# A change to a kernel

A Trainium2 kernel in raw Bass. Each change is traced through the code before it is run; then its result is given, and at the end why.

## The inputs

From the reference program:

~~~python
kernel_name = 'mk_flamingo_gated_d1_seqx_r8_a2ba96'
~~~

The reference program's inputs, by name, type and shape:

~~~text
x: float32 [4, 256, 256]
ctx_1024: float32 [4, 256, 128]
fside_BxSx2_0: float32 [4, 256, 2]
g_xattn: float32 [1]
g_ffn: float32 [1]
L0_xattn_Wq: float32 [256, 256]
L0_xattn_Wkv: float32 [128, 512]
L0_xattn_Wout: float32 [256, 256]
L0_xattn_bout: float32 [256]
L0_ffn_sw1: float32 [2, 256, 176]
L0_ffn_sb1: float32 [2, 176]
L0_ffn_sw2: float32 [2, 176, 256]
L0_ffn_sb2: float32 [2, 256]
L0_ffn_rw1: float32 [32, 256, 176]
L0_ffn_rb1: float32 [32, 176]
L0_ffn_rw2: float32 [32, 176, 256]
L0_ffn_rb2: float32 [32, 256]
L0_ffn_router_w: float32 [256, 32]
L0_ffn_router_b: float32 [32]
~~~

## The kernel

This version passes the check below. Parts that the changes do not touch are left out, as marked.

~~~python
from contextlib import ExitStack
import numpy as np
import concourse.bass as bass
from concourse import mybir
ALU = mybir.AluOpType
ACT = mybir.ActivationFunctionType
AX = mybir.AxisListType
F32 = mybir.dt.float32
F32R = mybir.dt.float32r
BF16 = mybir.dt.bfloat16
U32 = mybir.dt.uint32
I32 = mybir.dt.int32
# ... lines 13 to 18 left out
):
# ... lines 20 to 23 left out
    NT = B * N // P
# ... lines 25 to 38 left out
    TOPK = 6
# ... lines 40 to 43 left out
    X_ID, X_EXP, X_GATE = D, D + 1, D + 1 + TOPK
    ROW = D + 16
    NB = (TOK * TOPK + NE * (P - 1)) // P
# ... lines 47 to 52 left out
    with ExitStack() as keep:
        def sb(name, shape, dt=F32, where=keep):
            return where.enter_context(nc.sbuf_tensor(name, shape, dt))
        def sem(name):
            return keep.enter_context(nc.semaphore(name))
# ... lines 58 to 90 left out
        dif, ex = (sb(n, [P, NT, TOPK]) for n in ("dif", "ex"))
# ... lines 92 to 100 left out
        slot = sb("slot", [P, NT, TOPK], U32)
# ... lines 102 to 111 left out
        probs = [sa(f"probs{i}", [P, TB, GH, N]) for i in range(2)]
        oT = [sa(f"oT{i}", [P, N]) for i in range(2)]
        rden = [sa(f"rden{i}", [P, TB, 2, GH]) for i in range(2)]
        wq_sb = sa("wq_sb", [P, KD, D])
        wkv_sb = sa("wkv_sb", [P, 2 * D])
        ctx_sb = sa("ctx_sb", [P, NT, C])
        pos_sb = sa("pos_sb", [P, NT, 2])
        ang = sa("ang", [P, 2, NT * 4])
        turns = sa("turns", [P, 2, NT * 4])
        trig = sa("trig", [P, 2, NT, 4])
        cos8 = sa("cos8", [P, NT, 4, 2])
        sin8 = sa("sin8", [P, NT, 4, 2])
        xn = sa("xn", [P, B, TB, D])
        xnT = sa("xnT", [P, B, TB, KD, P])
        ctxT = sa("ctxT", [P, NT, P])
        qk32 = [sa(f"qk32{i}", [P, 2, TB, D]) for i in range(2)]
        Vpairs = Vx[:, :, :, :].rearrange("p n (m s h) r -> p n m s h r", s=2, h=GH)
        attnT = [Vx[:, n].rearrange("p h r -> p (h r)")[:, 0:TB * D].rearrange("p (t k q) -> p t k q", t=TB, k=KD)
                 for n in (0, 3)]
        turned = [v[:, :, :, :].rearrange("p t h n -> p (t h n)").rearrange("p (n s t c) -> p n s t c", n=2, s=2, t=TB)
                  for v in probs]
        v_flat = Vx[:, :, :, :].rearrange("p n h r -> p (n h r)")
        XROW_AT, CHOSEN_AT = TB * D, 3 * H * HR + TB * D
        PLACED_AT = XROW_AT + NT * ROW
        xrow = v_flat[:, XROW_AT:PLACED_AT].rearrange("p (n c) -> p n c", c=ROW)
        placed = v_flat[:, PLACED_AT:PLACED_AT + TB * TOPK * NE].rearrange("p (t k e) -> p t k e", t=TB, k=TOPK)
        marks = v_flat[:, CHOSEN_AT:CHOSEN_AT + TB * TOPK * NE].bitcast(BF16).rearrange("p (i t k e) -> p i t k e", i=2, t=TB, k=TOPK)
        chosen = [marks[:, i] for i in range(2)]
        assert PLACED_AT + TB * TOPK * NE <= 3 * H * HR and CHOSEN_AT + TB * TOPK * NE <= 4 * H * HR
        xT32 = attn[:, :, :].rearrange("p (b t) d -> p b (t d)", t=TB).rearrange("p b (k n) -> p b k n", k=KD)
        counted = blank[:, 0:(TB + 1) * NE].rearrange("p (t e) -> p t e", e=NE)
        roundup = blank[:, P:P + NE]
        halfsum = placed[:, 0, :, :].rearrange("p k e -> p (k e)")[:, 0:TB * TOPK * NE // 4].bitcast(BF16).rearrange(
            "p (t k e) -> p t k e", t=TB, k=TOPK // 2)
        HS_AT = 6 * H * HR
        hs = [v_flat[:, at:at + NS * HID] for at in (HS_AT, HS_AT + NS * HID)]
        HST_AT = HS_AT + 2 * NS * HID
        hsT = [v_flat[:, at:at + SHT * P].rearrange("p (t n) -> p t n", n=P) for at in (HST_AT, HST_AT + SHT * P)]
        early.close()
        w2 = sb("w2", [P, NE, 2, D])
        assert w2.shape[1] * 2 * D == 2 * NT * H * HR
        sb("hole", [P, NT, H, HR])
        xs = [sb(f"xs{i}", [P, ROW]) for i in range(ROWS_AHEAD)]
        xT = [sb(f"xT{i}", [P, KD, P]) for i in range(3)]
        hb = [sb(f"hb{i}", [P, HID]) for i in range(2)]
        hT = [sb(f"hT{i}", [P, 2, P]) for i in range(2)]
        gate = [sb(f"gate{i}", [P, 1]) for i in range(2)]
        gated = [sb(f"gated{i}", [P, TOPK]) for i in range(2)]
        ob = [sb(f"ob{i}", [P, D]) for i in range(SUMS)]
        upto_j = sb("upto_j", [P, P])
        later = sb("later", [P, NBP], BF16)
        be_i = sb("be_i", [P, NBP], I32)
        be = sb("be", [P, NBP])
        is_be = sb("is_be", [NE, NBP])
        b1b = sb("b1b", [P, 2, NBP])
        sb("spare", [P, SPARE])
        w1 = sb("w1", [P, KD, NE * HID])
        acc = w1[:, :, :].rearrange("p k n -> p (k n)")[:, 0:SUMS * NT * D].rearrange("p (s t d) -> p s t d", s=SUMS, t=NT)
        xd = nc.dram_tensor("rows_by_block", [NB * P, ROW], F32, kind="Internal").ap()
        yd = [nc.dram_tensor(f"sum{i}", [TOK + P, D], F32, kind="Internal").ap() for i in range(SUMS)]
        res = x_sb
        psum = keep.enter_context(nc.psum_tensor("psum", [P, 8, BANK], F32))
        banks = [psum[:, i, :] for i in range(8)]
        x_ld = [sem(f"x_ld{b}") for b in range(B)]
        ctx_ld = [sem(f"ctx_ld{b}") for b in range(B)]
        pos_ld, wq_ld, wkv_ld, gate_ld, out_w_ld, ws_ld, w1_ld, w2_ld = (
            sem(n) for n in ("pos_ld", "wq_ld", "wkv_ld", "gate_ld", "out_w_ld", "ws_ld", "w1_ld", "w2_ld"))
        warm = sem("warm")
        turn_mul = sem("turn_mul")
        ident_ok, pads_ok, pool_step = sem("ident_ok"), sem("pads_ok"), sem("pool_step")
        v_pads_ok = sem("v_pads_ok")
        dve_step, act_step = sem("dve_step"), sem("act_step")
        consts_ok, var_ok, root_ok, rstd_ok = (sem(n) for n in ("consts_ok", "var_ok", "root_ok", "rstd_ok"))
        ang_ok, trig_ok, xn_ok, xT_mm, xT_ok, cT_mm, cT_ok = (
            sem(n) for n in ("ang_ok", "trig_ok", "xn_ok", "xT_mm", "xT_ok", "cT_mm", "cT_ok"))
        q_mm, kv_mm, rot_ok, qkv_read, hi_ok, lo_ok, v_ok = (
            sem(n) for n in ("q_mm", "kv_mm", "rot_ok", "qkv_read", "hi_ok", "lo_ok", "v_ok"))
        t_mm, t_ok, s_mm, s_max, mhi_ok, m_ok, t2_mm, q2_ok, st_mm, exp_ok, pv_mm, o_ok, ot_mm, rd_ok, norm_ok = (
            sem(n) for n in ("t_mm", "t_ok", "s_mm", "s_max", "mhi_ok", "m_ok", "t2_mm", "q2_ok",
                             "st_mm", "exp_ok", "pv_mm", "o_ok", "ot_mm", "rd_ok", "norm_ok"))
# ... lines 192 to 197 stand in the diff
        nstep_ok, at8_ok, exp_row_ok, rk_ok, had_ok, upto_ok, placed_ok, pool_placed = (
            sem(n) for n in ("nstep_ok", "at8_ok", "exp_row_ok", "rk_ok", "had_ok", "upto_ok", "placed_ok", "pool_placed"))
        later_ok, be_mm, be_ok, isbe_ok, b1_mm, b1_ok = (
            sem(n) for n in ("later_ok", "be_mm", "be_ok", "isbe_ok", "b1_mm", "b1_ok"))
        gfh_ok, ones_ok, sh_mm, hs_ok, st2_mm, hsT_ok, so_mm, shared_ok = (
            sem(n) for n in ("gfh_ok", "ones_ok", "sh_mm", "hs_ok", "st2_mm", "hsT_ok", "so_mm", "shared_ok"))
        xs_ld = [sem(f"xs_ld{i}") for i in range(ROWS_AHEAD)]
        xb_mm, xbT_ok, hb_mm, hb_ok, hbT_mm, hT_ok, o_mm, gate_ok, ob_ok = (
            sem(n) for n in ("xb_mm", "xbT_ok", "hb_mm", "hb_ok", "hbT_mm", "hT_ok", "o_mm", "gate_ok", "ob_ok"))
        summed = [sem(f"summed{i}") for i in range(SUMS)]
        sum_ld = [[sem(f"sum_ld{i}_{b}") for b in range(B)] for i in range(SUMS)]
        sum_ok, stored = sem("sum_ok"), sem("stored")
        norm0_ok = sem("norm0_ok")
        A_CT, A_XT, A_Q, A_WARM = banks[0:2], banks[6:8], banks[0:2], banks[7]
        A_KV = [psum[:, 2:4, :], psum[:, 4:6, :]]
        S_BANK, ST_BANK, O_BANK, T_BANK, T2_BANK = banks[0:3], banks[3:5], banks[5], banks[6], banks[7]
        C_AT = [[T_BANK, T_BANK] for b in range(B - 1)] + [[S_BANK[0], T2_BANK]]
        C_PJ = [[T_BANK, T_BANK] for b in range(B - 1)] + [[S_BANK[0], S_BANK[1]]]
        C_XT, C_LG = [T_BANK] * (B - 1) + [T2_BANK], [T_BANK[:, 0:TB * NE]] * (B - 1) + [T2_BANK[:, 0:TB * NE]]
        C_RK = [v[:, 0:TB * NE] for v in (T_BANK, T_BANK, O_BANK, O_BANK[:, P:2 * P])]
        C_UP = [v[:, TB * NE:(TB + 1) * NE] for v in (T_BANK, T_BANK, O_BANK, O_BANK[:, P:2 * P])]
        C_BE = O_BANK[:, 0:NBP]
        C_B1 = [O_BANK[:, N + c * P:N + c * P + NBP] for c in range(2)]
        assert (TB + 1) * NE <= P and B * NE == P
        SH_BANK, SHT_BANK = banks[2:4], [banks[4], banks[1]]
        SO_BANK = [banks[6][:, 0:D], banks[0][:, 0:D]]
        XT_BANK, H_BANK, HT_BANK, Y_BANK = [banks[6], banks[3]], [banks[0], banks[7]], banks[1:3], banks[4:6]
        ATTN_STEPS = [NG * (b + 1) + 5 for b in range(B - 1)]
        EARLY = B - 2
        PROJ_AT = [14, 23, 30]
        PROJ_STEPS = {14: (0, 0), 15: (0, 1), 23: (1, 0), 24: (1, 1), 30: (2, 0)}
        ROWS_AT = [18, 27]
        ROWS_STEPS = {v: b for b, v in enumerate(ROWS_AT)}
        SCORE_STEPS = {v + 1: b for b, v in enumerate(ROWS_AT)}
        COUNT_AT = [22, 31]
        COUNT_STEPS = {v: b for b, v in enumerate(COUNT_AT)}
        SB, STB = len(S_BANK), len(ST_BANK)
        OUT_BANK = T2_BANK[:, N:2 * N]
        LAST_ST = {GROUPS - 2: [ST_BANK[0], ST_BANK[1], S_BANK[0], S_BANK[1]],
                   GROUPS - 1: [S_BANK[2], ST_BANK[0], ST_BANK[1], S_BANK[0]]}
        def st_bank(g, n):
            return LAST_ST[g][n] if g in LAST_ST else ST_BANK[n % STB]
        xf = x.rearrange("b (t p) d -> p (b t) d", p=P)
        of = out.rearrange("b (t p) d -> p (b t) d", p=P)
        def rows_to_partitions(v, n):
            return v.partition_broadcast(n)
        block = keep.enter_context(nc.Block())
        @block.sync
        def _(sp):
            cf = ctx.rearrange("b (t p) c -> p (b t) c", p=P)
            def load_rows(b):
                sp.dma_start(x_sb[:, TB * b:TB * b + TB, :], xf[:, TB * b:TB * b + TB, :]).then_inc(x_ld[b], 16)
            def load_context(b):
                sp.dma_start(ctx_sb[:, TB * b:TB * b + TB, :], cf[:, TB * b:TB * b + TB, :]).then_inc(ctx_ld[b], 16)
            load_context(0)
            load_rows(0)
            sp.dma_start(wkv_sb[:, :], wkv).then_inc(wkv_ld, 16)
            load_context(1)
            load_rows(1)
            sp.dma_start(wq_sb[:, :, :], wq.rearrange("(k p) n -> p k n", p=P)).then_inc(wq_ld, 16)
            load_context(2)
            load_context(3)
            load_rows(2)
            load_rows(3)
            sp.dma_start(gx[:, :], rows_to_partitions(g_xattn, P)).then_inc(gate_ld, 16)
            sp.dma_start(gf[:, :], rows_to_partitions(g_ffn, P)).then_inc(gate_ld, 16)
            sp.dma_start(wout_sb[:, :, :], wout.rearrange("(k p) n -> p k n", p=P)).then_inc(out_w_ld, 16)
            sp.dma_start(rtw_sb[:, :, :], router_w.rearrange("(k p) n -> p k n", p=P)).then_inc(out_w_ld, 16)
            sp.dma_start(bout_sb[:, :], rows_to_partitions(bout, P)).then_inc(out_w_ld, 16)
            sp.dma_start(rtb_sb[:, :], rows_to_partitions(router_b, P)).then_inc(out_w_ld, 16)
            sp.dma_start(rb1_sb[:, :], rb1).then_inc(ws_ld, 16)
            for k in range(KD):
                sp.dma_start(w1s[:, k, :].rearrange("p (e h) -> p e h", h=HID),
                             sw1.rearrange("e (k p) h -> p k e h", p=P)[:, k]).then_inc(ws_ld, 16)
            sflat1 = sb1.rearrange("e h -> (e h)")
            for t in range(SHT):
                rows = P if t < SFULL else SREST
                sp.dma_start(b1s[0:rows, t:t + 1], sflat1[t * P:t * P + rows].rearrange("(p a) -> p a", a=1)).then_inc(ws_ld, 16)
            sflat2 = sw2.rearrange("e h n -> (e h) n")
            sp.dma_start(w2s[:, 0:SFULL, :], sflat2[0:SFULL * P, :].rearrange("(t p) n -> p t n", p=P)).then_inc(ws_ld, 16)
            sp.dma_start(w2s[0:SREST, SFULL, :], sflat2[SFULL * P:NS * HID, :]).then_inc(ws_ld, 16)
            sp.dma_start(w2s[SREST:SREST + NS, SFULL, :], sb2).then_inc(ws_ld, 16)
            sp.wait_ge(blank_ok, 1)
            sp.dma_start(xd.rearrange("(n p) c -> p n c", p=P),
                         blank[:, :].unsqueeze(1).to_broadcast([P, NB, ROW])).then_inc(blank_st, 16)
            for i in range(SUMS):
                sp.dma_start(yd[i].rearrange("(n p) c -> p n c", p=P),
                             blank[:, 0:D].unsqueeze(1).to_broadcast([P, NT + 1, D])).then_inc(blank_st, 16)
            sp.wait_ge(q_mm, B)
            sp.wait_ge(kv_mm, TB * B)
            sp.wait_ge(turn_mul, 2 * B)
            sp.wait_ge(qkv_read, B)
            sp.wait_ge(lo_ok, 2 * B)
            for k in range(KD):
                sp.dma_start(w1[:, k, :].rearrange("p (e h) -> p e h", h=HID),
                             rw1.rearrange("e (k p) h -> p k e h", p=P)[:, k]).then_inc(w1_ld, 16)
            def load_second(e0, e1):
                for c in range(2):
                    sp.dma_start(w2[0:HC, e0:e1, c, :],
                                 rw2[e0:e1, c * HC:(c + 1) * HC, :].rearrange("e p n -> p e n")).then_inc(w2_ld, 16)
            for b in range(B):
                sp.wait_ge(t_mm, NG * (b + 1))
                sp.wait_ge(t2_mm, NG * (b + 1))
# ... lines 301 to 307 stand in the diff
                    sp.wait_ge(xb_mm, b - ROWS_AHEAD + 1)
                    sp.wait_ge(summed[b % SUMS], 16 * ((b - ROWS_AHEAD) // SUMS + 1))
                sp.dma_start(xs[r][:, :], xd[b * P:(b + 1) * P, :]).then_inc(xs_ld[r], 16)
            for n in range(SUMS):
                i = (NB + n) % SUMS
                sp.wait_ge(summed[i], 16 * len(range(i, NB, SUMS)))
                if n == 0:
                    sp.wait_ge(hb_mm, NB)
                for b in range(B):
                    sp.dma_start(acc[:, i, TB * b:TB * b + TB, :],
                                 yd[i][b * N:(b + 1) * N, :].rearrange("(t p) d -> p t d", p=P)).then_inc(sum_ld[i][b], 16)
            for b in range(B):
                sp.wait_ge(sum_ok, B * (SUMS - 1) + b + 1)
                sp.dma_start(of[:, TB * b:TB * b + TB, :], res[:, TB * b:TB * b + TB, :]).then_inc(stored, 16)
            sp.wait_ge(stored, 16 * B)
        @block.gpsimd
        def _(pool):
            steps = [0]
            WHOLE = float(1.5 * 2 ** 23)
            def then(ins):
                steps[0] += 1
                ins.then_inc(pool_step, 1)
                pool.wait_ge(pool_step, steps[0])
            then(pool.memset(ident[:, :], 0.0))
            pool.affine_select(out=ident[:, :], in_=ident[:, :], compare_op=ALU.not_equal, fill=1.0,
                               base=0, pattern=[[-1, P]], channel_multiplier=1).then_inc(ident_ok, 1)
            pool.wait_ge(ident_ok, 1)
            pool.tensor_copy(ident_r[:, :], ident[:, :]).then_inc(ident_ok, 1)
            pool.memset(Qx[:, :, :, R_MAX:HR].bitcast(F32), 0.0).then_inc(pads_ok, 1)
            then(pool.memset(halves[:, :], -0.5))
            def inverse_root(n, tiles):
                pool.wait_ge(var_ok, n)
                pool.tensor_tensor(rough[:, tiles], veps[:, tiles], halves[:, tiles], ALU.pow).then_inc(root_ok, 1)
            Vp = Vx[:, :, :, :].rearrange("p n (m s h) r -> p (n m) s h r", s=2, h=GH)
            pool.memset(Vp[:, :, 0, :, HD:HD + 1], 1.0)
            pool.memset(Vp[:, :, 0, :, HD + 1:HR], 0.0)
            inverse_root(1, slice(0, TB))
            inverse_root(2, slice(TB, 2 * TB))
            pool.memset(Vp[:, :, 1, :, 0:SLOT], 0.0)
            pool.memset(Vp[:, :, 1, :, SLOT + HD:SLOT + HD + 1], 1.0)
            pool.memset(Vp[:, :, 1, :, SLOT + HD + 1:HR], 0.0).then_inc(v_pads_ok, 1)
            inverse_root(3, slice(2 * TB, NT))
            then(pool.memset(blank[:, :], 0.0))
            pool.iota(blank[:, X_ID:X_ID + 1].bitcast(U32), pattern=[[0, 1]], base=TOK, channel_multiplier=1).then_inc(blank_ok, 1)
            for b in range(B):
                pool.wait_ge(hi_ok, 2 * b + 1)
                rows = slice(TB * b, TB * b + TB)
                q32, k32 = (qk32[b % 2][:, n].rearrange("p t (h d) -> p t h d", d=HD) for n in range(2))
                pool.tensor_tensor(Kx[:, rows, :, 2 * HD:3 * HD], k32, Kx[:, rows, :, 0:HD], ALU.subtract).then_inc(lo_ok, 1)
                pool.wait_ge(hi_ok, 2 * b + 2)
                pool.tensor_tensor(Qx[:, rows, :, HD:2 * HD], q32, Qx[:, rows, :, 0:HD], ALU.subtract).then_inc(lo_ok, 1)
            def residual_with_bias(n):
                if n == 0:
                    pool.wait_ge(act_step, 2)
                    pool.wait_ge(out_w_ld, 64)
                    then(pool.tensor_scalar(bout_sb[:, :], bout_sb[:, :], gx[:, 0:1], None, ALU.mult))
                    pool.wait_ge(xn_ok, NT)
                pool.tensor_tensor(x_sb[:, n, :], x_sb[:, n, :], bout_sb[:, :], ALU.add).then_inc(xb_ok, 1)
            def maxima(g):
                b, n = g // NG, g % NG
                dst = Qx[:, TB * b:TB * b + TB, GH * n:GH * n + GH, :]
                pool.wait_ge(s_max, 4 * g + 4)
                pool.tensor_copy(dst[:, :, :, R_MAX], nmax[g % 2][:, :, :]).then_inc(mhi_ok, 1)
                pool.wait_ge(mhi_ok, g + 1)
                pool.tensor_tensor(dst[:, :, :, R_MAX + 1], nmax[g % 2][:, :, :], dst[:, :, :, R_MAX],
                                   ALU.subtract).then_inc(m_ok, 1)
            def constants(part):
                if part == 0:
                    pool.memset(every[:, :], 1.0)
                    then(pool.memset(before_[:, :], 1.0))
                    pool.affine_select(out=before_[:, :], in_=before_[:, :], compare_op=ALU.is_ge, fill=0.0,
                                       base=-1, pattern=[[1, P]], channel_multiplier=-1).then_inc(ramps_ok, 1)
                if part == 1:
                    pool.wait_ge(pv_mm, NG)
                    pool.iota(xrow[:, 0:2 * TB, X_ID].bitcast(U32), pattern=[[P, 2 * TB]], base=0, channel_multiplier=1).then_inc(id_ok, 1)
                    pool.iota(ramp_e[:, :], pattern=[[1, NE]], base=0, channel_multiplier=0, allow_small_or_imprecise_dtypes=True)
                if part == 2:
                    pool.iota(ramp_b[:, :], pattern=[[1, NBP]], base=0, channel_multiplier=0, allow_small_or_imprecise_dtypes=True)
                    pool.iota(ramp_p[:, :], pattern=[[0, 1]], base=0, channel_multiplier=1,
                              allow_small_or_imprecise_dtypes=True).then_inc(ramps_ok, 1)
                if part == 3:
                    pool.wait_ge(pv_mm, 2 * NG)
                    pool.iota(xrow[:, 2 * TB:NT, X_ID].bitcast(U32), pattern=[[P, NT - 2 * TB]], base=2 * TB * P,
                              channel_multiplier=1).then_inc(id_ok, 1)
            def scales(b):
                tiles = slice(TB * b, TB * b + TB)
                inverse_root(b + 4, tiles)
                pool.wait_ge(root_ok, b + 4)
                then(pool.tensor_tensor(newton[:, tiles], rough[:, tiles], rough[:, tiles], ALU.mult))
                then(pool.tensor_tensor(newton[:, tiles], newton[:, tiles], veps[:, tiles], ALU.mult))
                then(pool.tensor_tensor(newton[:, tiles], newton[:, tiles], halves[:, tiles], ALU.mult))
                then(pool.tensor_tensor(newton[:, tiles], newton[:, tiles], consts[:, 3, 0:TB], ALU.add))
                pool.tensor_tensor(rstd[:, tiles], rough[:, tiles], newton[:, tiles], ALU.mult).then_inc(nstep_ok, 1)
                pool.wait_ge(nstep_ok, b + 1)
            def row_early(n):
                pool.wait_ge(pv_mm, NG)
                pool.tensor_scalar(xrow[:, n, 0:D], x_sb[:, n, :], mv[:, n, 0:1], rstd[:, n:n + 1],
                                   ALU.subtract, ALU.mult).then_inc(xn2_ok, 1)
            def mask_early(b):
                rows = slice(TB * b, TB * b + TB)
                c = chosen[b]
                some = halfsum[:, :, :, :]
                pool.wait_ge(ch_ok, b + 1)
                then(pool.tensor_tensor(some, c[:, :, 0:TOPK // 2, :], c[:, :, TOPK // 2:TOPK, :], ALU.add))
                then(pool.tensor_tensor(mask[:, rows, :], some[:, :, 0, :], some[:, :, 1, :], ALU.add))
                pool.tensor_tensor(mask[:, rows, :], mask[:, rows, :], some[:, :, 2, :], ALU.add).then_inc(mask_ok, 1)
            def marks_of(b):
                rows = slice(TB * b, TB * b + TB)
                pool.wait_ge(at8_ok, b + 1)
                pool.tensor_tensor(dif[:, rows, :], top8[:, rows, 0:TOPK],
                                   top8[:, rows, 0].unsqueeze(2).to_broadcast([P, TB, TOPK]), ALU.subtract).then_inc(dif_ok, 1)
                pool.tensor_copy(xrow[:, rows, X_EXP:X_EXP + TOPK], at8[:, rows, 0:TOPK]).then_inc(exp_row_ok, 1)
            def blocks_needed(b):
                pool.wait_ge(rk_ok, b + 1)
                then(pool.tensor_scalar(roundup, counted[:, TB, :], 1.0 / P, (P - 1) / (2 * P), ALU.mult, ALU.add))
                then(pool.tensor_scalar(roundup, roundup, WHOLE, None, ALU.add))
                pool.tensor_scalar(blocks[:, b, :], roundup, WHOLE, None, ALU.subtract).then_inc(had_ok, 1)
                pool.wait_ge(had_ok, 1)
            def places_early(b):
                pool.wait_ge(upto_ok, 1)
                then(pool.tensor_tensor(new_off[:, b, :], upto[:, b, :], blocks[:, b, :], ALU.subtract))
                then(pool.tensor_scalar(new_off[:, B - 1, :], new_off[:, b, :], float(P), None, ALU.mult))
                then(pool.tensor_tensor(place[:, :, :], counted[:, 0:TB, :],
                                        new_off[:, B - 1, :].unsqueeze(1).to_broadcast([P, TB, NE]), ALU.add))
                pool.tensor_tensor(placed[:, :, :, :], chosen[b][:, :, :, :],
                                   place[:, :, :].unsqueeze(2).to_broadcast([P, TB, TOPK, NE]), ALU.mult).then_inc(placed_ok, 1)
                then(pool.tensor_tensor(masks[:, b, :], mask[:, 0, :], mask[:, 1, :], ALU.add))
                then(pool.tensor_copy(old_off[:, b + 1, :], new_off[:, b, :]))
                pool.tensor_scalar(rows_full[:, b, :], blocks[:, b, :], float(P), None, ALU.mult).then_inc(masks_ok, 1)
                pool.wait_ge(masks_ok, 1)
            def deal(first, last):
                for j in range(first, last):
                    n, k = j // TOPK, j % TOPK
                    b = n // TB
                    if k == 0 and n % TB == 0:
                        pool.wait_ge(blank_st, 16 * (SUMS + 1))
                        pool.wait_ge(id_ok, 1 + b // 2)
                        pool.wait_ge(xn2_ok, TB * (b + 1))
# ... lines 446 to 453 stand in the diff
                maxima(g)
                if g < NT:
                    residual_with_bias(g)
                if 10 <= g < 13:
                    constants(g - 10)
                if g == 20:
                    constants(3)
                for b in range(EARLY):
                    if g == SCALES_AT[b]:
                        scales(b)
                    if g == SCALES_AT[b] + 1:
                        row_early(TB * b)
                        row_early(TB * b + 1)
                    if g == ROWS_AT[b] + 2:
                        marks_of(b)
                    if g == ROWS_AT[b] + 3:
                        mask_early(b)
                if g == COUNT_AT[0] + 1:
                    blocks_needed(0)
                if g == COUNT_AT[0] + 2:
                    places_early(0)
                if g in DEALT_AT:
                    deal(*DEALT_AT[g])
            deal(DEALT_AT[31][1], EACH + 2)
            inverse_root(EARLY + 4, slice(TB * EARLY, TB * EARLY + TB))
            deal(EACH + 2, EACH + 4)
            pool.wait_ge(pv_mm, GROUPS)
            pool.wait_ge(root_ok, EARLY + 4)
            for i in range(2):
                pool.memset(hT[i][HC - HC % 32:P, 1, :], 1.0).then_inc(ones_ok, 1)
                pool.wait_ge(ones_ok, 2 * i + 1)
                pool.memset(hsT[i][SREST:P, SFULL, :], 1.0).then_inc(ones_ok, 1)
                pool.wait_ge(ones_ok, 2 * i + 2)
            deal(EACH + 4, EACH + 10)
            inverse_root(B + 3, slice(NT - TB, NT))
            deal(EACH + 10, NT * TOPK)
            for b in range(NB):
                i = b % SUMS
                pool.wait_ge(ob_ok, b + 1)
                if b >= SUMS:
                    pool.wait_ge(summed[i], 16 * (b // SUMS))
                pool.indirect_dma_start(yd[i], bass.IndirectOffsetOnAxis(ap=xs[b % ROWS_AHEAD][:, X_ID:X_ID + 1].bitcast(U32), axis=0),
                                        ob[i][:, :], None, compute_op=ALU.add).then_inc(summed[i], 16)
        @block.scalar
        def _(act):
            act.dma_start(pos_sb[:, :, :], pos.rearrange("b (t p) a -> p (b t) a", p=P)).then_inc(pos_ld, 16)
            def context(b):
                act.wait_ge(cT_mm, b + 1)
                act.activation(ctxT[:, TB * b:TB * b + TB, :],
                               A_CT[b % 2][:, (b // 2) * TB * P:(b // 2 + 1) * TB * P].rearrange("p (t q) -> p t q", q=P),
                               ACT.Copy).then_inc(cT_ok, 1)
            def normalise_rows(b, dst, done):
                for t in range(TB):
                    n = TB * b + t
                    act.activation(dst[:, t, :], x_sb[:, n, :], ACT.Identity, bias=shift[:, n:n + 1],
                                   scale=rstd[:, n:n + 1]).then_inc(done, 1)
            def evacuate(b):
                act.wait_ge(xT_mm, b + 1)
                act.activation(xnT[:, b], A_XT[b % 2].rearrange("p (t k q) -> p t k q", t=TB, k=KD), ACT.Copy).then_inc(xT_ok, 1)
            context(0)
            context(1)
            act.wait_ge(ang_ok, 1)
            act.activation(trig[:, :, :, :], ang[:, :, :].rearrange("p s (t f) -> p s t f", f=4), ACT.Sin).then_inc(trig_ok, 1)
            def read_values(b):
                act.wait_ge(kv_mm, TB * (b + 1))
                for second in range(2):
                    act.activation(Vpairs[:, TB * b:TB * b + TB, :, second, :, SLOT * second:SLOT * second + HD],
                                   A_KV[b % 2][:, :, D:2 * D].rearrange("p t (m s h d) -> p t m s h d", s=2, h=GH, d=HD)[:, :, :, second],
                                   ACT.Copy).then_inc(v_ok, 1)
            def evacuate_t(i):
                act.wait_ge(t_mm, i + 1)
                act.activation(QK[i % RING][:, :, :], T_BANK[:, :].rearrange("p (a n) -> p a n", a=2), ACT.Copy).then_inc(t_ok, 1)
            def high_parts(b):
                rows = slice(TB * b, TB * b + TB)
                q32, k32 = (qk32[b % 2][:, n].rearrange("p t (h d) -> p t h d", d=HD) for n in range(2))
                act.wait_ge(rot_ok, 2 * b + 1)
                act.activation(Kx[:, rows, :, 0:HD], k32, ACT.Copy).then_inc(hi_ok, 1)
                act.activation(Kx[:, rows, :, HD:2 * HD], k32, ACT.Copy)
                act.wait_ge(rot_ok, 2 * b + 2)
                act.activation(Qx[:, rows, :, 0:HD], q32, ACT.Copy).then_inc(hi_ok, 1)
# ... lines 534 to 695 left out
        def _(dve):
# ... lines 697 to 845 left out
            def normalised_rows(b):
                normalise_rows(b, xrow[:, TB * b:TB * b + TB, 0:D], xn2_ok)
# ... lines 848 to 865 left out
            def choice_of(b):
                rows = slice(TB * b, TB * b + TB)
                return dve.tensor_tensor(chosen[b % 2][:, :, :, :], ramp_e[:, :].unsqueeze(1).unsqueeze(1).to_broadcast([P, TB, TOPK, NE]),
                                         xrow[:, rows, X_EXP:X_EXP + TOPK].unsqueeze(3).to_broadcast([P, TB, TOPK, NE]), ALU.is_equal)
# ... lines 870 to 873 left out
            def gate_sums(b):
# ... lines 875 to 878 left out
                dve.scalar_tensor_tensor(out=xrow[:, rows, X_GATE:X_GATE + TOPK], in0=ex[:, rows, :], scalar=gf[:, 0:1],
                                         in1=red[:, 1, rows].unsqueeze(2).to_broadcast([P, TB, TOPK]),
# ... lines 881 to 935 left out
            def choose(b):
# ... lines 937 to 939 left out
                dve.tensor_tensor(dif[:, rows, :], top8[:, rows, 0:TOPK],
                                  top8[:, rows, 0].unsqueeze(2).to_broadcast([P, TB, TOPK]), ALU.subtract).then_inc(dif_ok, 1)
                then(dve.tensor_copy(xrow[:, rows, X_EXP:X_EXP + TOPK], at8[:, rows, 0:TOPK]))
                then(choice_of(b))
                mask_of(b)
            def places(b):
# ... lines 946 to 966 left out
                then(dve.tensor_tensor(placed[:, :, :, :], chosen[b % 2][:, :, :, :],
                                       place[:, :, :].unsqueeze(2).to_broadcast([P, TB, TOPK, NE]), ALU.mult))
# ... lines 969 to 992 left out
            def shared_sum(n):
                dve.wait_ge(so_mm, n + 1)
                dve.scalar_tensor_tensor(out=x_sb[:, n, :], in0=SO_BANK[n % 2], scalar=gfh[:, 0:1], in1=x_sb[:, n, :],
                                         op0=ALU.mult, op1=ALU.add).then_inc(shared_ok, 1)
# ... lines 997 to 1034 left out
            def block_gate(b):
# ... lines 1036 to 1039 left out
                dve.scalar_tensor_tensor(out=gated[b % 2][:, :], in0=xs[r][:, X_EXP:X_EXP + TOPK], scalar=be[:, b:b + 1],
                                         in1=xs[r][:, X_GATE:X_GATE + TOPK], op0=ALU.is_equal, op1=ALU.mult,
# ... lines 1042 to 1056 left out
            for n in range(SUMS):
                i = (NB + n) % SUMS
                for b in range(B):
# ... lines 1060 to 1063 left out
                    else:
                        dve.wait_ge(shared_ok, NT)
                    dve.tensor_tensor(res[:, rows, :], x_sb[:, rows, :], acc[:, i, rows, :], ALU.add).then_inc(sum_ok, 1)
        @block.tensor
        def _(pe):
# ... lines 1069 to 1257 left out
            def second_rows_transposed(b):
# ... lines 1259 to 1263 left out
                for t in range(TB):
                    for k in range(KD):
                        n = (t * KD + k) * P
                        ins = pe.transpose(C_XT[b][:, n:n + P], xrow[:, TB * b + t, k * P:(k + 1) * P], ident[:, :])
# ... lines 1268 to 1325 left out
                    output_projection(*PROJ_STEPS[i])
                if i in ROWS_STEPS:
                    second_rows_transposed(ROWS_STEPS[i])
                if i in SCORE_STEPS:
                    router_scores(SCORE_STEPS[i])
                if i in COUNT_STEPS:
                    counts(COUNT_STEPS[i])
            pairs(shifted_score(GROUPS - 3, 2), shifted_score(GROUPS - 3, 3))
            outputs(PAIRS - 3)
            transposed_with_max(GROUPS - 1)
            pe.wait_ge(s_max, 4 * GROUPS)
            pairs(*(shifted_score(GROUPS - 2, n) for n in range(GH)))
            pe.wait_ge(rk_ok, EARLY)
            output_projection(B - 2, TB - 1)
            values(GROUPS - 3)
            pairs(*(shifted_score(GROUPS - 1, n) for n in range(GH)))
            values(GROUPS - 2)
            outputs(PAIRS - 2)
            values(GROUPS - 1)
            def shared_hidden(n):
                if n == 0:
                    pe.wait_ge(ws_ld, 16 * (KD + SHT + 4))
                    pe.wait_ge(exp_ok, 4 * GROUPS)
                if n >= 2:
                    pe.wait_ge(hs_ok, n - 1)
                for k in range(KD):
                    ins = pe.matmul(SH_BANK[n % 2][:, 0:NS * HID], xT32[:, n // TB, k, (n % TB) * P:(n % TB + 1) * P], w1s[:, k, :],
                                    start=(k == 0), stop=(k == KD - 1))
                ins.then_inc(sh_mm, 1)
            def shared_transposed(n):
                pe.wait_ge(hs_ok, n + 1)
                if n == 1:
                    pe.wait_ge(pj_ok, TB * B)
                if n >= 2:
                    pe.wait_ge(hsT_ok, n - 1)
                for t in range(SHT):
                    rows = P if t < SFULL else SREST
                    ins = pe.transpose(SHT_BANK[n % 2][0:rows, t * P:(t + 1) * P], hs[n % 2][:, t * P:t * P + rows], ident[:, :])
                ins.then_inc(st2_mm, 1)
            def shared_out(n):
                pe.wait_ge(hsT_ok, n + 1)
                if n == 0:
                    pe.wait_ge(lg_ok, B - 1)
                if n >= 2:
                    pe.wait_ge(shared_ok, n - 1)
                for t in range(SHT):
                    rows = P if t < SFULL else SREST + NS
                    ins = pe.matmul(SO_BANK[n % 2], hsT[n % 2][0:rows, t, :], w2s[0:rows, t, :], start=(t == 0), stop=(t == SHT - 1))
                ins.then_inc(so_mm, 1)
            shared_hidden(0)
            outputs(PAIRS - 1)
            second_rows_transposed(B - 2)
            shared_hidden(1)
            router_scores(B - 2)
            pe.wait_ge(pj_ok, TB * (B - 1))
            pe.wait_ge(norm0_ok, 1)
            attention_tile_transposed(B - 1, 0).then_inc(aT_mm, 1)
            pe.wait_ge(norm_ok, PAIRS)
            attention_tile_transposed(B - 1, 1).then_inc(aT_mm, 1)
            shared_transposed(0)
            for t in range(TB):
                output_projection(B - 1, t)
            counts(B - 2)
            shared_out(0)
            shared_transposed(1)
            shared_hidden(2)
            shared_out(1)
            shared_transposed(2)
            shared_hidden(3)
            second_rows_transposed(B - 1)
            shared_transposed(3)
            router_scores(B - 1)
            shared_out(2)
            shared_hidden(4)
            counts(B - 1)
            shared_transposed(4)
            shared_out(3)
            shared_hidden(5)
            shared_transposed(5)
            shared_out(4)
# ... lines 1406 to 1411 stand in the diff
            for c in range(2):
                ins = pe.matmul(C_B1[c][0:HC, :], rb1_sb[:, c * HC:(c + 1) * HC], is_be[:, :], start=True, stop=True)
            ins.then_inc(b1_mm, 1)
            shared_hidden(7)
            shared_transposed(7)
            shared_out(6)
            shared_out(7)
            assert NT == 8
            expert = {}
            def block_transposed(b):
                r = b % ROWS_AHEAD
                pe.wait_ge(xs_ld[r], 16 * (b // ROWS_AHEAD + 1))
                if b >= 2:
                    pe.wait_ge(xbT_ok, b - 1)
                for k in range(KD):
                    ins = pe.transpose(XT_BANK[b % 2][:, k * P:(k + 1) * P], xs[r][:, k * P:(k + 1) * P], ident[:, :])
                ins.then_inc(xb_mm, 1)
# ... lines 1429 to 1434 stand in the diff
                    ins = pe.matmul(H_BANK[b % 2][:, 0:HID], xT[b % 3][:, k, :], w1[:, k, bass.ds(expert[b] * HID, HID)],
                                    start=(k == 0), stop=(k == KD - 1))
                ins.then_inc(hb_mm, 1)
            def block_hidden_transposed(b):
                pe.wait_ge(hb_ok, b + 1)
                if b >= 2:
                    pe.wait_ge(hT_ok, b - 1)
                for c in range(2):
                    ins = pe.transpose(HT_BANK[b % 2][0:HC, c * P:(c + 1) * P], hb[b % 2][:, c * HC:(c + 1) * HC], ident[:, :])
                ins.then_inc(hbT_mm, 1)
            def block_second(b):
                pe.wait_ge(hT_ok, b + 1)
                if b >= 2:
                    pe.wait_ge(ob_ok, b - 1)
                for c in range(2):
                    rows = HC + c
                    ins = pe.matmul(Y_BANK[b % 2][:, 0:D], hT[b % 2][0:rows, c, :],
# ... lines 1452 to 1458 stand in the diff
            pe.wait_ge(ones_ok, 4)
            pe.wait_ge(w1_ld, 16 * KD)
            pe.wait_ge(w2_ld, 16 * (4 * B + 1))
            for b in range(-3, NB):
                if b + 3 < NB:
                    block_transposed(b + 3)
                if 0 <= b + 2 < NB:
                    block_first(b + 2)
                if 0 <= b + 1 < NB:
                    block_hidden_transposed(b + 1)
                if b >= 0:
                    block_second(b)
_INS = ['x', 'ctx_1024', 'fside_BxSx2_0', 'g_xattn', 'g_ffn', 'L0_xattn_Wq', 'L0_xattn_Wkv', 'L0_xattn_Wout',
        'L0_xattn_bout', 'L0_ffn_sw1', 'L0_ffn_sb1', 'L0_ffn_sw2', 'L0_ffn_sb2', 'L0_ffn_rw1', 'L0_ffn_rb1',
        'L0_ffn_rw2', 'L0_ffn_rb2', 'L0_ffn_router_w', 'L0_ffn_router_b']
_OUTS = [((4, 256, 256), 'float32')]
def kernel(**inputs):
    import numpy as _np
    import concourse.bacc as _bacc
    from concourse import mybir as _mybir
    from concourse.bass_utils import run_bass_kernel_spmd as _run
    nc = _bacc.Bacc("TRN2", target_bir_lowering=False, num_devices=1)
    arrays, args = {}, []
    for name in _INS:
        a = _np.ascontiguousarray(inputs[name])
        arrays[f"in_{name}_dram"] = a
        args.append(nc.dram_tensor(f"in_{name}_dram", a.shape, _mybir.dt.from_np(a.dtype), kind="ExternalInput").ap())
    for i, (shape, dtype) in enumerate(_OUTS):
        dt = _mybir.dt.from_np(_np.dtype(dtype))
        args.append(nc.dram_tensor(f"out_{i}_dram", shape, dt, kind="ExternalOutput").ap())
    gated_cross_attention_moe(nc, *args)
    r = _run(nc, [arrays], core_ids=[0])
    got = tuple(r.results[0][f"out_{i}_dram"] for i in range(len(_OUTS)))
    return got[0]
~~~

## The check

Each version is built for the chip and then run in the instruction-level simulator with its race detector on. The run must end, and the outputs must be finite and agree with the reference within bounds. A version can fail by a data race, a semaphore race, a deadlock, NaN or inf, wrong values, a read of memory that it has not written, or a refusal by the build. The simulator fills memory that was never written with NaN and refuses most reads of bytes that still belong to an earlier tile. The race detector takes semaphore waits and drains, with what follows from them, as order. Queue order serves between TensorE's matmuls and transposes, except in the row-tile case below; on another engine it does not order a compute instruction's write after an earlier compute instruction's read, whatever the distance. It also counts as data races, when nothing orders them, two engines on one PSUM bank and 32-partition quadrant, reads included; two matmuls from different row tiles of one tiling mode into one bank and quadrant; and two Pool instructions in which different Q7 cores both read or both write the same 16 partitions, the cores being counted from each operand's start partition. A wait on an engine's compute instruction covers its earlier compute instructions. Most reads of SBUF or PSUM bytes last written under another tensor's name are refused, padding included.

## Change 1, to the kernel above

~~~diff
--- before.py
+++ after.py
@@ -192,6 +192,7 @@
         aT_mm, aT_ok, pj_mm, xn2_ok, x2T_mm, x2T_ok, lg_mm, lg_ok, pj_ok, xb_ok = (
             sem(n) for n in ("aT_mm", "aT_ok", "pj_mm", "xn2_ok", "x2T_mm", "x2T_ok", "lg_mm", "lg_ok", "pj_ok", "xb_ok"))
         blank_ok, id_ok, ramps_ok, blank_st = (sem(n) for n in ("blank_ok", "id_ok", "ramps_ok", "blank_st"))
+        near_end = sem("near_end")
         dif_ok, ex_ok, mask_ok, masks_ok, rk_mm, row_ok, slot_ok, dealt = (
             sem(n) for n in ("dif_ok", "ex_ok", "mask_ok", "masks_ok", "rk_mm", "row_ok", "slot_ok", "dealt"))
         raw_ok, ch_ok = sem("raw_ok"), sem("ch_ok")
@@ -301,7 +302,8 @@
                 for first in (0, NE // 2):
                     load_second(first + b * NE // (2 * B), first + (b + 1) * NE // (2 * B))
             sp.dma_start(w2[HC:HC + 1, :, 1, :], rb2.rearrange("(a e) n -> a e n", a=1)).then_inc(w2_ld, 16)
-            sp.wait_ge(dealt, 16 * NT * TOPK)
+            sp.wait_ge(near_end, 16)
+            sp.wait_ge(dealt, 16 * (NT * TOPK - 1))
             for b in range(NB):
                 r = b % ROWS_AHEAD
                 if b >= ROWS_AHEAD:
@@ -446,8 +448,9 @@
                         pool.wait_ge(row_ok, b + 1)
                         pool.wait_ge(slot_ok, b + 1)
                     pool.indirect_dma_start(xd, bass.IndirectOffsetOnAxis(ap=slot[:, n, k:k + 1], axis=0),
-                                            xrow[:, n, :], None).then_inc(dealt, 16)
+                                            xrow[:, n, :], None).then_inc(near_end if j == NEAR_END else dealt, 16)
             EACH = TB * TOPK
+            NEAR_END = NT * TOPK - 9
             DEALT_AT = {27: (0, 2), 28: (2, 4), 29: (4, 6), 30: (6, 7), 31: (7, 9)}
             SCALES_AT = [16, 25]
             for g in range(GROUPS):
@@ -1406,6 +1409,7 @@
             shared_hidden(6)
             pe.wait_ge(later_ok, 1)
             pe.matmul(C_BE, every[:, :], later[:, :], start=True, stop=True).then_inc(be_mm, 1)
+            pe.wait_ge(near_end, 16)
             shared_transposed(6)
             shared_out(5)
             pe.wait_ge(isbe_ok, 1)
@@ -1429,6 +1433,8 @@
             def block_first(b):
                 expert[b] = pe.value_load(be_i[0:1, b:b + 1], min_val=0, max_val=NE - 1)
                 pe.wait_ge(xbT_ok, b + 1)
+                if b == 0:
+                    pe.wait_ge(shared_ok, NT)
                 if b >= 2:
                     pe.wait_ge(hb_ok, b - 1)
                 for k in range(KD):
@@ -1452,7 +1458,7 @@
                                     w2[0:rows, bass.ds(expert[b], 1), c, :].rearrange("p a n -> p (a n)"),
                                     start=(c == 0), stop=(c == 1))
                 ins.then_inc(o_mm, 1)
-            pe.wait_ge(shared_ok, NT)
+            pe.wait_ge(shared_ok, NT - 1)
             pe.wait_ge(slot_ok, B)
             pe.wait_ge(b1_ok, 1)
             pe.wait_ge(be_ok, 1)
~~~

### Trace

1. The hunks, in order.
- A semaphore `near_end` is added.
- SP replaces `wait_ge(dealt, 16 * NT * TOPK)` by `near_end` at 16 plus `dealt` at `16 * (NT * TOPK - 1)`, before the `xs` loads from `xd`.
- Pool's `deal` sends the increment of one scatter, j == NEAR_END, to `near_end`; `NEAR_END = NT * TOPK - 9`.
- PE waits for `near_end` at 16 between the C_BE matmul and `shared_transposed(6)`.
- `block_first(0)` gains `wait_ge(shared_ok, NT)`.
- The PE wait ahead of the block loop falls from `shared_ok` NT to NT - 1.

2. Scatter counts. NT = 8 and TOPK = 6, so j runs 0..47. The calls cover (0,2), (2,4), (4,6), (6,7), (7,9), then (9,14), (14,16), (16,22), (22,48), with EACH = 12. NEAR_END = 39 occurs once, in the last call. The other 47 post 16 each to `dealt`: 752 = 16 * 47. SP's pair of waits therefore asks for every increment of all 48 DMAs.

3. Can either wait be met while a scatter is unfinished? For indirect DMAs issued by Pool, all 16 engines post +1, and only the full count means landed. 752 is the total of `dealt` and 16 the total of `near_end`, so neither can be filled by a later DMA. The reads of `xd` stay ordered behind every write. `NEAR_END` is bound before the first call of `deal`, so the closure finds it.

4. Does PE's wait on `near_end` close a cycle? Scatter 39 is n = 6, k = 3, b = 3. Its group entered at j = 36 with `xn2_ok` 8, `row_ok` 4, `slot_ok` 4, `id_ok` 2 and `blank_st` 16 * (SUMS + 1). PE's feeders for these are `second_rows_transposed(3)`, `router_scores(3)` and `counts(3)`, all issued before `shared_hidden(4)`, ahead of the new wait. Pool's other needs before j = 39 are `pv_mm` GROUPS, `root_ok` and `var_ok` for the last inverse root; the first comes from `values(GROUPS - 1)`, earlier still. No `ob_ok` wait precedes the deal.

5. Could DVE hold `slot_ok` 4 behind PE work after the new wait, such as `so_mm` 6, `st2_mm` 7 or `b1_mm`? PE already passed `later_ok` 1, and `later` follows from the block counts of the last batch, so DVE has progressed that far. Whether the last slot increment comes before `shared_sum(5)` stands in omitted DVE lines. Nothing printed makes slots wait on them.

6. The lowered wait. SO_BANK is bank 6 for even n and bank 0 for odd n. `shared_sum(n)` on DVE increments `shared_ok` once in turn, so 7 means n = 6 has finished reading bank 6, and only n = 7, on bank 0, may be open.

7. The first block trips. b = -3: `block_transposed(0)` writes XT_BANK[0] = bank 6, free at 7. b = -2: `block_transposed(1)` writes bank 3, then `block_first(0)` writes H_BANK[0] = bank 0. Does bank 0 race with the last shared sum? The new `if b == 0: wait_ge(shared_ok, NT)` stands before its matmuls. Bank 3 last held `shared_hidden(7)`; `shared_transposed(7)` waited for `hs_ok` 8, so its reader is done.

8. The later trips. b = -1: bank 6 again for block 2, bank 7 for block 1, bank 1 for `block_hidden_transposed(0)`, all queued behind the wait for 8. Bank 1 last held `shared_transposed(7)`, whose reader is covered by `hsT_ok` 8 in `shared_out(7)`. Y_BANK 4 and 5 follow later, with `b1_ok` behind them. A middle block b = 20 keeps its `xbT_ok`, `hb_ok`, `hT_ok` and `ob_ok` waits; the last, NB - 1, likewise.

9. Is there a new overlap in SBUF? The evacuation of block 0 into `xT[0]` can now run before `shared_sum(7)` completes. That sum touches bank 0, `gfh` and `x_sb`; none lies in `xT`. hsT lies in `v_flat`, under `hole`, not under `xT`. The value load of `be_i` still follows `be_ok`.

10. Can `block_first(0)` hang on `shared_ok` 8? It needs `so_mm` 8, issued by `shared_out(7)` before the loop. The old code demanded 8 before any block transpose, so DVE cannot have placed a block wait ahead of `shared_sum(7)`.

11. Is `dealt` waited for elsewhere at the old total? None of the printed waits does; the omitted ACT and DVE lines are not visible.

12. Weighing. No fault follows from the printed lines. The riskiest new access is the write of bank 0 by `block_first(0)` against `shared_sum(7)`, closed by its own `shared_ok` NT wait; the early write of bank 6 is closed by NT - 1. A small risk of deadlock remains in unseen DVE order. The forecast is a pass.

Verdict before the run: it passes the check (chance of passing: 88 in 100).

### Result

The version passed the check. It also gave the right result on a Trainium2 chip.

## Why change 1 passed

A near version failed with a semaphore race:

~~~text
SemaphoreRace: PE (I-5899) waits for semaphore $178 dealt >= 640, which can be met by Pool (I-602) (incremented it to 16), Pool (I-605) (incremented it to 32), Pool (I-612) (incremented it to 48), Pool (I-615) (incremented it to 64), Pool (I-625) (incremented it to 80), Pool (I-628) (incremented it to 96), Pool (I-641) (incremented it to 112), Pool (I-648) (incremented it to 128), Pool (I-651) (incremented it to 144), Pool (I-654) (incremented it to 160), Pool (I-657) (incremented it to 176), Pool (I-660) (incremented it to 192), Pool (I-668) (incremented it to 208), Pool (I-671) (incremented it to 224), Pool (I-676) (incremented it to 240), Pool (I-679) (incremented it to 256), Pool (I-692) [cut]
~~~

From that version to this one:

~~~diff
--- before.py
+++ after.py
@@ -193,4 +193,5 @@
             sem(n) for n in ("aT_mm", "aT_ok", "pj_mm", "xn2_ok", "x2T_mm", "x2T_ok", "lg_mm", "lg_ok", "pj_ok", "xb_ok"))
         blank_ok, id_ok, ramps_ok, blank_st = (sem(n) for n in ("blank_ok", "id_ok", "ramps_ok", "blank_st"))
+        near_end = sem("near_end")
         dif_ok, ex_ok, mask_ok, masks_ok, rk_mm, row_ok, slot_ok, dealt = (
             sem(n) for n in ("dif_ok", "ex_ok", "mask_ok", "masks_ok", "rk_mm", "row_ok", "slot_ok", "dealt"))
@@ -302,5 +303,6 @@
                     load_second(first + b * NE // (2 * B), first + (b + 1) * NE // (2 * B))
             sp.dma_start(w2[HC:HC + 1, :, 1, :], rb2.rearrange("(a e) n -> a e n", a=1)).then_inc(w2_ld, 16)
-            sp.wait_ge(dealt, 16 * NT * TOPK)
+            sp.wait_ge(near_end, 16)
+            sp.wait_ge(dealt, 16 * (NT * TOPK - 1))
             for b in range(NB):
                 r = b % ROWS_AHEAD
@@ -447,6 +449,7 @@
                         pool.wait_ge(slot_ok, b + 1)
                     pool.indirect_dma_start(xd, bass.IndirectOffsetOnAxis(ap=slot[:, n, k:k + 1], axis=0),
-                                            xrow[:, n, :], None).then_inc(dealt, 16)
+                                            xrow[:, n, :], None).then_inc(near_end if j == NEAR_END else dealt, 16)
             EACH = TB * TOPK
+            NEAR_END = NT * TOPK - 9
             DEALT_AT = {27: (0, 2), 28: (2, 4), 29: (4, 6), 30: (6, 7), 31: (7, 9)}
             SCALES_AT = [16, 25]
@@ -1407,5 +1410,5 @@
             pe.wait_ge(later_ok, 1)
             pe.matmul(C_BE, every[:, :], later[:, :], start=True, stop=True).then_inc(be_mm, 1)
-            pe.wait_ge(dealt, 16 * (NT * TOPK - 8))
+            pe.wait_ge(near_end, 16)
             shared_transposed(6)
             shared_out(5)
~~~

The riskiest point is the wait that PE now makes in the middle of Pool's 48 scatters. In the near version it was `pe.wait_ge(dealt, 16 * (NT * TOPK - 8))`, that is 640, while the scatters together bring `dealt` to 768. The message says that this wait "can be met by" a long list of Pool increments. The scatters can be in flight together, so different subsets of their increments can make 640. The rule comes from the message. The DMA skill page gives the mechanism: engines finish independently, and DMAs sharing a semaphore can fill a count early.

Here `near_end if j == NEAR_END else dealt` gives scatter 39 a semaphore of its own. Its total is 16, and both `wait_ge(near_end, 16)` lines ask for exactly that. SP's `wait_ge(dealt, 16 * (NT * TOPK - 1))` asks for 752, the whole total of the other 47. No printed wait on `dealt` or `near_end` stops at a partial count, and SP still waits for all 48 before it reads `xd`.

The lowered `shared_ok` wait holds too. NT - 1 releases bank 6 for `block_transposed(0)`, and the NT wait in `block_first(0)` guards bank 0. The PE wait closes no cycle in the printed code, because `second_rows_transposed(B - 1)`, `router_scores(B - 1)` and `counts(B - 1)` are issued before it.

The trace in hindsight. The forecast was right. Step 3 decided it, with the counts of step 2: 16 and 752 are full totals.

Step 4 is false in "all issued before `shared_hidden(4)`": `counts(B - 1)` comes after `shared_hidden(4)`, though still before the new wait. Its "Pool's other needs before j = 39 are `pv_mm` GROUPS, `root_ok` and `var_ok`" is also incomplete: Pool waits for `s_max`, `ch_ok`, `ones_ok` and others as well. The conclusion stands.

Step 5 left DVE's slot order open and rested on left-out lines; the pass settles that no deadlock arises there. Step 9 placed `hsT` partly through left-out allocations. Step 11 could not see the ACT and DVE waits; the pass settles that none hangs on the old total of 768. The chip run also gave the right result.

To carry over. When a wait is placed partway through a stream of DMAs that may be in flight together, check that the awaited count is the full total of its semaphore at that point, or that each increment it leaves out is ordered after the wait or after the increments it counts; failing that, one cure is to give a marker DMA a semaphore of its own, as here, with the final waits covering both totals.
